# Cross-attention layer followed by a top-3 mixture-of-experts with shared experts

A Trainium2 kernel in raw Bass, and a series of changes to it. Each change is traced through the code, then its result is given.

The kernel first runs eight batches of 16-head cross-attention as a software pipeline: every engine walks `steps`, and PE, ACT, DVE, Pool and SP hand buffers to each other through counted semaphores. DVE then ranks each token's top 3 of 15 experts, and Pool scatters the token rows into `slots_dram`, one padded region per expert. A four-turn loop adds the shared experts to `x1_all`, with PE writing `o_bank[k]` and DVE reading it. A `BODIES` loop of 16 turns loads four 128-row tiles each, runs their expert on PE, ACT and DVE, and has Pool scatter the rows to `y_dram`. Some semaphores are seeded by DVE memsets so that the first turn's waits pass.

## The inputs

The reference program's inputs, by name, type and shape:

~~~text
x: float32 [8, 256, 128]
ctx_1024: float32 [8, 256, 128]
L0_xattn_Wq: float32 [128, 128]
L0_xattn_bq: float32 [128]
L0_xattn_Wk: float32 [128, 128]
L0_xattn_bk: float32 [128]
L0_xattn_Wv: float32 [128, 128]
L0_xattn_bv: float32 [128]
L0_xattn_Wo: float32 [128, 128]
L0_xattn_bo: float32 [128]
L0_ffn_gate_w: float32 [15, 128]
L0_ffn_fc1_w: float32 [15, 256, 128]
L0_ffn_fc1_b: float32 [15, 256]
L0_ffn_geglu_mult: float32 [15, 128]
L0_ffn_fc2_w: float32 [15, 128, 128]
L0_ffn_fc2_b: float32 [15, 128]
L0_ffn_s_fc1_w: float32 [512, 128]
L0_ffn_s_fc1_b: float32 [512]
L0_ffn_s_geglu_mult: float32 [256]
L0_ffn_s_fc2_w: float32 [128, 256]
L0_ffn_s_fc2_b: float32 [128]
~~~

## The kernel

This version passes the check below. Parts that the changes do not touch are left out, as marked.

~~~python
from contextlib import ExitStack
import numpy as np
import concourse.bass as bass
from concourse import mybir
F32 = mybir.dt.float32
BF16 = mybir.dt.bfloat16
I32 = mybir.dt.int32
U32 = mybir.dt.uint32
ACT = mybir.ActivationFunctionType
ALU = mybir.AluOpType
AX = mybir.AxisListType
P = 128
BATCHES, SEQ, D = 8, 256, 128
HEADS = 16
HD = D // HEADS
QT = SEQ // P
TILES = BATCHES * QT
E, TOPK, F, FS = 15, 3, 128, 256
SHARED = FS // F
EA = E + SHARED
SCALE = float(HD) ** -0.5
EPS = 1e-5
MASKED = -3.0e38
BANK = 512
GROUPS = 12
BURSTS = 6
TOPW = E + 1 + 8
T = BATCHES * SEQ
ROW = D + 2
REGION = T + P
UNIT = REGION // P
UNROLL = 4
SLOT_TILES = -(-(T * TOPK // P + E - 1) // UNROLL) * UNROLL
BODIES = SLOT_TILES // UNROLL
CHUNKS = 4
ROUNDS = [(0, 16)]
IOTAS = 10
TABLES = 3
NOBODY = 1.0e6
Q_ROWS = [(0, 0, 3), (3, 0, 2), (5, 0, 1)]
K_ROWS = [(0, 0, 1), (1, 0, 1), (2, 0, 1), (3, 1, 1), (4, 1, 1), (5, 2, 1)]
QX_ROWS = [(0, 0, 2), (2, 0, 1)]
KX_ROWS = [(0, 0, 1), (1, 0, 1), (2, 1, 1)]
M_ROW = 6 * HD
S_SLOTS = [(0, 2), (2, 4), (4, 6), (6, 8), (8, 10), (10, 11), (11, 12)] + [(12, 12)] * 5
class Batch:
    def __init__(self, c, turn=None):
        self.c, self.turn = c, turn
    def __add__(self, n):
        return Batch(self.c + n, self.turn)
    @property
    def real(self):
        return 0 <= self.c < BATCHES
    @property
    def par(self):
        return self.c % 2
    def val(self, per, k):
        v = per * self.c + k
        return v if self.turn is None else self.turn * (2 * per) + v
    def half(self, per, k):
        v = per * (self.c // 2) + k
        return v if self.turn is None else self.turn * per + v
    def tile(self, width):
        v = self.c * width
        return v if self.turn is None else self.turn * (2 * width) + v
def steps(eng, step):
    for c in range(-3, 1):
        step(Batch(c))
    with eng.Fori(0, 2) as turn:
        step(Batch(1, turn))
        step(Batch(2, turn))
    for c in range(5, BATCHES + 1):
        step(Batch(c))
def head_of(r, i, j):
    return 8 * r + 2 * j + i
def build(nc, ins, out):
    with ExitStack() as ctx:
        def sb(name, shape, dt=F32):
            return ctx.enter_context(nc.sbuf_tensor(name, shape, dt))
        def ps(name):
            return ctx.enter_context(nc.psum_tensor(name, [P, BANK], F32))
        def sem(name):
            return ctx.enter_context(nc.semaphore(name))
        s_bank = [ps("s_bank0"), ps("s_bank1")]
        t_bank = [ps("t_bank0"), ps("t_bank1")]
        o_bank = [ps("o_bank0"), ps("o_bank1")]
        m_bank = [ps("m_bank0"), ps("m_bank1")]
        parts_dram = nc.dram_tensor("parts_dram", [2, 2, 3, P, SEQ], BF16).ap()
        slots_dram = nc.dram_tensor("slots_dram", [(E + 1) * REGION, ROW], F32).ap()
        y_dram = nc.dram_tensor("y_dram", [TOPK * T, D], F32).ap()
# ... lines 91 to 215 left out
        x1n_saved = sem("x1n_saved")
        def within(m, first, n, w):
            flat = m[:].rearrange("p h t -> p (h t)").bitcast(F32)
            return flat[:, first:first + n * w].rearrange("p (n w) -> p n w", w=w)
# ... lines 220 to 231 left out
        top_place = sb("top_place", [P, TILES, 8])
        to_slot = sb("to_slot", [P, TILES, TOPK], I32)
        picked = sb("picked", [P, TILES, TOPK, E])
        weight = sb("weight", [P, TILES, TOPK])
        tile_ge = sb("tile_ge", [E, P // HD])
        n_tiles = sb("n_tiles", [E, 1])
        n_tiles_b = sb("n_tiles_b", [E, 1], BF16)
        skip = sb("skip", [E, 1])
        ends = sb("ends", [E, 1])
        passed = sb("passed", [E, 2, SLOT_TILES], BF16)
        tile_e = sb("tile_e", [P, SLOT_TILES], I32)
        tile_row = sb("tile_row", [P, SLOT_TILES])
        tile_row_i = sb("tile_row_i", [P, SLOT_TILES], I32)
        slot_row = sb("slot_row", [P, SLOT_TILES])
        pad_at = sb("pad_at", [P, 16], I32)
        gelu = within(qy[0], 0, 4, SEQ)
        act_ = within(qy[0], 4 * SEQ, 4, SEQ)
        slots = within(qy[1], 0, UNROLL, ROW)
        hb = within(qy[1], UNROLL * ROW, UNROLL, 2 * F)
        sxT = within(ky[0], 0, UNROLL, P)
        ge = within(ky[0], UNROLL * P, UNROLL, F)
        ae = within(ky[0], 2 * UNROLL * P, UNROLL, F)
        aeT = within(ky[0], 3 * UNROLL * P, UNROLL, P)
        ye = within(ky[1], 0, UNROLL, D)
        which_k = sb("which_k", [P, UNROLL])
        home_f = sb("home_f", [P, UNROLL])
        nowhere = sb("nowhere", [P, 1], I32)
        home = sb("home", [P, UNROLL], I32)
        held = sb("held", [P, SLOT_TILES])
        seq = sem("gate_math")
        less_max = sem("less_max")
        exp_gate = sem("exp_gate")
        w2_scaled = sem("w2_scaled")
        iotas = sem("iotas")
        mask_ready = sem("mask_ready")
        ranked = sem("ranked")
        offs_ready = sem("offs_ready")
        tiles_counted = sem("tiles_counted")
        n_ready = sem("n_ready")
        ends_done = sem("ends_done")
        passed_ready = sem("passed_ready")
        tiles_known = sem("tiles_known")
        tables_ready = sem("tables_ready")
        dispatched = sem("dispatched")
# ... lines 276 to 279 left out
        sh_y_done = sem("sh_y_done")
        sh_added = sem("sh_added")
        slot_in = [sem(f"slot_in{u}") for u in range(UNROLL)]
        x_turned = sem("x_turned")
# ... lines 284 to 290 left out
        y_done = sem("y_done")
        home_step = sem("home_step")
        y_ready = sem("y_ready")
        y_taken = sem("y_taken")
# ... lines 295 to 301 left out
        def reg_values(src, engine, top, why):
            return nc.values_load_multi_w_load_instructions(src, engines=[engine], min_val=0, max_val=top,
                                                            skip_runtime_bounds_check_because=why)[1]
        def rows(dram, par, which, first, n):
            return dram[par, which, first:first + n].rearrange("r (d h) t -> (r d) (h t)", h=HEADS)
        block = ctx.enter_context(nc.Block())
        @block.sync
        def _(sp):
# ... lines 310 to 322 left out
            def store_part(par, r):
                sp.dma_start(parts_dram[par, :, r].rearrange("k p t -> p k t"),
                             parts[par][:, r]).then_inc(parts_out[par], 16)
            def load(dst, which, table, par, done):
                for row, first, n in table:
                    sp.dma_start(dst[row * HD:(row + n) * HD].rearrange("p h t -> p (h t)"),
                                 rows(parts_dram, par, which, first, n)).then_inc(done, 16)
            def step(b):
                if (b + 1).real:
                    c, par = b + 1, (b + 1).par
                    if (b + -1).real:
                        sp.wait_ge(t_done, (b + -1).val(GROUPS, GROUPS))
                    else:
                        sp.wait_ge(y_zeroed, 4)
                    sp.wait_ge(parts_out[par], c.half(48, 48))
                    load(qy[par], 0, Q_ROWS, par, y_load[par])
                    load(ky[par], 1, K_ROWS, par, y_load[par])
                if (b + 3).real:
                    if (b + 1).real:
                        sp.wait_ge(v_done, (b + 1).val(1, 1))
                    sp.dma_start(ctxT[(b + 3).par][:], ins["ctxT"][:, bass.ds((b + 3).tile(SEQ), SEQ)]
                                 ).then_inc(ctx_in[(b + 3).par], 16)
                if (b + 2).real:
                    c, par = b + 2, (b + 2).par
                    sp.wait_ge(hi_ready, c.val(1, 1))
                    store_part(par, 0)
                    sp.wait_ge(mid_ready, c.val(1, 1))
                    store_part(par, 1)
                    sp.wait_ge(parts_out[par], c.half(48, 32))
                    if not b.real:
                        sp.wait_ge(x_zeroed, 4)
                    load(qx[par], 0, QX_ROWS, par, x_load[par])
                    load(kx[par], 1, KX_ROWS, par, x_load[par])
                    sp.wait_ge(lo_ready, c.val(1, 1))
                    store_part(par, 2)
                if b.c == -1:
                    sp.dma_start(w1[:], ins["w1T"]).then_inc(ffn_w_in, 16)
                    sp.dma_start(w2[:], ins["w2T"]).then_inc(ffn_w_in, 16)
                    sp.dma_start(b1[:], ins["b1"]).then_inc(ffn_w_in, 16)
                    sp.dma_start(mult[:], ins["mult"]).then_inc(ffn_w_in, 16)
                    sp.dma_start(b1_row[:].rearrange("p e f -> p (e f)"),
                                 ins["b1_row"].partition_broadcast(P)).then_inc(ffn_w_in, 16)
                    sp.dma_start(b2_row[:].rearrange("p e f -> p (e f)"),
                                 ins["b2_row"].partition_broadcast(P)).then_inc(ffn_w_in, 16)
            steps(sp, step)
            sp.wait_ge(iotas, IOTAS)
            sp.dma_start(slots_dram[E * REGION:E * REGION + P, :], pad_rows[:]).then_inc(padded, 16)
            sp.wait_ge(tables_ready, TABLES)
            at = reg_values(pad_at[0:1, 0:E], mybir.EngineType.SP, E * REGION, "a region has room for its rows")
            for e in range(E):
                sp.dma_start(slots_dram[bass.ds(at[e], P), :], pad_rows[:]).then_inc(padded, 16)
            sp.wait_ge(padded, 16 * (E + 1))
            sp.wait_ge(dispatched, 16 * TILES * TOPK)
            with sp.Fori(0, BODIES) as i:
                row = reg_values(tile_row_i[0:1, bass.ds(UNROLL * i, UNROLL)], mybir.EngineType.SP, E * REGION,
                                 "the last region's first row is the maximum")
                for u in range(UNROLL):
                    sp.wait_ge(x_turned, UNROLL * i + u + 1)
                    sp.wait_ge(home_step, 3 * i + 3)
                    sp.dma_start(slots[:, u, :], slots_dram[bass.ds(row[u], P), :]).then_inc(slot_in[u], 16)
            for u in range(UNROLL):
                sp.wait_ge(scattered[u], 16 * (BODIES + 1))
            y_v = y_dram.rearrange("(k t p) d -> k p t d", k=TOPK, p=P)
            n = TILES // CHUNKS
# ... lines 387 to 390 left out
            for c in range(CHUNKS):
                sp.wait_ge(combined, (c + 1) * n * TOPK)
                sp.dma_start(out_v[:, c * n:(c + 1) * n, :], x1_all[:, c * n:(c + 1) * n, :]).then_inc(out_done, 16)
            sp.wait_ge(out_done, 16 * CHUNKS)
        @block.tensor
        def _(pe):
# ... lines 397 to 489 left out
            def on_transposes(b):
                pe.wait_ge(norm_done, b.val(1, 1))
                for t in range(QT):
                    last = nc.tensor.transpose(m_bank[0][:, t * P:(t + 1) * P], on[:, t, :], ident[:])
                last.then_inc(onT_done, 1)
# ... lines 495 to 514 left out
            def x1n_transposes(b):
                pe.wait_ge(x1n_ready, b.val(QT, QT))
                for t in range(QT):
                    last = nc.tensor.transpose(m_bank[1][:, t * P:(t + 1) * P], x1n[:, t, :], ident[:])
                last.then_inc(x1nT_done, 1)
            def gate_logits(b):
                pe.wait_ge(x1nT_evac, b.val(2, 2))
                for t in range(QT):
                    last = mm(m_bank[1][:, 16 * t:16 * t + E], x1nT[:, t * P:(t + 1) * P], gate[:],
                              start=True, stop=True)
                last.then_inc(gate_done, 1)
            pe.wait_ge(consts, 4)
            pe.wait_ge(attn_w_in, 16 * 11)
            def step(b):
                for slot in range(GROUPS):
                    if (b + 1).real:
                        for g in range(*S_SLOTS[slot]):
                            s_group(b + 1, g)
                    if b.real:
                        t_group(b, slot)
                    if slot == 0 and (b + 2).real:
                        xn_transposes(b + 2)
                    if slot == 2 and (b + 2).real:
                        qk_proj(b + 2)
                    if slot == 3 and (b + -1).real:
                        o_transposes(b + -1)
                    if slot == 4 and (b + 1).real:
                        v_proj(b + 1)
                    if slot == 6 and (b + -1).real:
                        on_transposes(b + -1)
                    if slot == 8 and (b + -1).real:
                        out_proj(b + -1)
                    if slot == 9 and (b + 1).real:
                        m_transposes(b + 1)
                    if slot == 10 and (b + -1).real:
                        x1n_transposes(b + -1)
                    if slot == 11 and (b + -1).real:
                        gate_logits(b + -1)
                    if slot == 1 and (b + -1).real:
                        av_burst(b + -1, BURSTS - 1)
                    if slot % 2 and slot >= 3 and b.real:
                        av_burst(b, (slot - 3) // 2)
            steps(pe, step)
            def rank(r):
# ... lines 559 to 562 left out
                for t in range(t1 - 1):
                    lo = max(t + 1, t0)
                    last = mm(view[:, lo - t0:, :], ones[:], mask_e[:, t:t + 1, :].to_broadcast([P, t1 - lo, E]),
                              start=False, stop=True, skip_group_check=True)
                last.then_inc(ranked, 1)
            for r in range(len(ROUNDS)):
# ... lines 569 to 571 left out
            for t in range(TILES):
                last = mm(m_bank[1][:, 16:16 + E], ones[:], mask_e[:, t, :], start=False, stop=True,
                          skip_group_check=True)
            last.then_inc(tiles_counted, 1)
# ... lines 576 to 578 left out
            pe.wait_ge(passed_ready, 1)
            mm(o_bank[1][:, 0:2 * SLOT_TILES], ones[0:E, :], passed[:].rearrange("p a j -> p (a j)"),
               start=True, stop=True).then_inc(tiles_known, 1)
            pe.wait_ge(ffn_w_in, 16 * 6)
            pe.wait_ge(w2_scaled, EA)
            pe.wait_ge(tables_ready, TABLES)
            with pe.Fori(0, BATCHES // 2) as i:
                for k in range(2):
                    xc = x1nT_all[:, bass.ds((2 * i + k) * SEQ, SEQ)]
                    for h in range(SHARED):
                        n = 2 * k + h
                        pe.wait_ge(sh_a, 4 * i + 1)
                        mm(h_bank[n][:, 0:SEQ], w1[:, E + h, 0:F], xc, start=True, stop=True)
                        mm(h_bank[n][:, SEQ:], w1[:, E + h, F:], xc, start=True, stop=True).then_inc(sh_h_done, 1)
                for k in range(2):
                    pe.wait_ge(sh_a, 4 * i + 2 * k + 3)
                    pe.wait_ge(sh_added, 2 * i + k + 1)
                    for t in range(QT):
                        yb = o_bank[k][:, t * P:(t + 1) * P]
                        mm(yb, ones32[:], b2_row[0:1, E, :], start=True, stop=False)
                        for h in range(SHARED):
                            last = mm(yb, act_[:, 2 * k + h, t * P:(t + 1) * P], w2[:, E + h, :],
                                      start=False, stop=(h == SHARED - 1))
                    last.then_inc(sh_y_done, 1)
            pe.wait_ge(sh_added, 2 + BATCHES)
            with pe.Fori(0, BODIES) as i:
                ex = reg_values(tile_e[0:1, bass.ds(UNROLL * i, UNROLL)], mybir.EngineType.PE, E, "counts at most E ends")
                def turn_x(u):
                    pe.wait_ge(slot_in[u], 16 * i + 16)
                    nc.tensor.transpose(m_bank[u // 2][:, (u % 2) * P:(u % 2 + 1) * P], slots[:, u, 0:D], ident[:]).then_inc(x_turned, 1)
                def fc1(u):
                    pe.wait_ge(sxT_evac, 2 * i + u // 2 + 1)
                    mm(h_bank[u][:, 0:2 * F], sxT[:, u, :],
                       w1[:, bass.ds(ex[u], 1), :].rearrange("p o f -> p (o f)"), start=True, stop=True).then_inc(h_done, 1)
                def turn_a(u):
                    pe.wait_ge(a_done, UNROLL * i + u + 1)
                    nc.tensor.transpose(m_bank[u % 2][:, 0:P], ae[:, u, :], ident[:]).then_inc(aT_done, 1)
                def fc2(u):
                    pe.wait_ge(aT_evac, UNROLL * i + u + 1)
                    pe.wait_ge(y_taken, UNROLL * i + u + 1)
                    mm(o_bank[u % 2][:, 0:D], aeT[:, u, :],
                       w2[:, bass.ds(ex[u], 1), :].rearrange("p o f -> p (o f)"), start=True, stop=True).then_inc(y_done, 1)
                for u in range(UNROLL):
                    turn_x(u)
# ... lines 623 to 632 left out
        def _(act):
            act.wait_ge(attn_w_in, 16 * 11)
            def step(b):
                for slot in range(GROUPS):
                    if b.real:
                        g = slot
                        act.wait_ge(t_done, b.val(GROUPS, g + 1))
                        if g >= 4:
                            act.wait_ge(av_done, b.val(BURSTS, (g - 4) // 2 + 1))
                        elif (b + -1).real:
                            act.wait_ge(av_done, b.val(BURSTS, (g - 4) // 2 + 1))
                        nc.scalar.activation(probs[:, g % 4, :], t_bank[g % 2][:], ACT.Exp,
                                             scale=SCALE).then_inc(exp_done, 1)
                    if slot == 0 and (b + 2).real:
                        act.wait_ge(xnT_done, (b + 2).val(1, 1))
                        if (b + 1).real:
                            act.wait_ge(qk_done, (b + 1).val(1, 1))
                        nc.scalar.activation(xnT[:], m_bank[0][:, 0:SEQ], ACT.Identity).then_inc(xnT_evac, 1)
                    if slot == 2 and (b + 2).real:
                        act.wait_ge(qk_done, (b + 2).val(1, 1))
                        if (b + 1).real:
                            act.wait_ge(rest_ready, (b + 1).val(1, 1))
                        for k, bias in enumerate((bq, bk)):
                            nc.scalar.activation(qk32[:, k, :], m_bank[1][:, k * SEQ:(k + 1) * SEQ], ACT.Identity,
                                                 bias=bias[:]).then_inc(qk_evac, 1)
                    if slot == 2 and (b + -1).real:
                        act.wait_ge(av_done, (b + -1).val(BURSTS, BURSTS))
                        nc.scalar.activation(o_sb[:], o_bank[(b + -1).par][:], ACT.Identity).then_inc(o_evac, 1)
                    if slot == 6 and (b + -1).real:
                        act.wait_ge(onT_done, (b + -1).val(1, 1))
                        nc.scalar.activation(onT[:], m_bank[0][:, 0:SEQ], ACT.Identity).then_inc(onT_evac, 1)
                    if slot == 9 and (b + 1).real:
                        act.wait_ge(mT_done, (b + 1).val(1, 1))
                        if b.real:
                            act.wait_ge(m_load[b.par], b.half(16, 16))
                        nc.scalar.activation(mT[:], m_bank[0][:].bitcast(BF16)[0:3 * HEADS, 0:SEQ],
                                             ACT.Identity).then_inc(mT_evac, 1)
                        act.wait_ge(mT_evac, (b + 1).val(1, 1))
                        if (b + -1).real:
                            act.wait_ge(t_done, (b + -1).val(GROUPS, GROUPS))
                        else:
                            act.wait_ge(y_zeroed, 4)
                        act.dma_start(qy[(b + 1).par][M_ROW:M_ROW + 3].rearrange("p h t -> p (h t)"),
                                      mT[:]).then_inc(m_load[(b + 1).par], 16)
                    if slot == 10 and (b + -1).real:
                        act.wait_ge(x1nT_done, (b + -1).val(1, 1))
                        for dst in (x1nT[:], x1nT_all[:, bass.ds((b + -1).tile(SEQ), SEQ)]):
                            nc.scalar.activation(dst, m_bank[1][:, 0:SEQ], ACT.Identity).then_inc(x1nT_evac, 1)
                        nc.scalar.activation(rows_all[:, bass.ds((b + -1).tile(QT), QT), 0:D], x1n[:],
                                             ACT.Identity).then_inc(x1n_saved, 1)
# ... lines 683 to 694 left out
                def evac_x(k):
                    act.wait_ge(x_turned, UNROLL * i + 2 * k + 2 + UNROLL)
                    nc.scalar.activation(sxT[:, 2 * k:2 * k + 2, :], m_bank[k][:, 0:2 * P].rearrange("p (u q) -> p u q", u=2),
                                         ACT.Identity).then_inc(sxT_evac, 1)
                def gelu_e(u):
                    act.wait_ge(hb_ready, UNROLL * i + u + 1)
                    nc.scalar.activation(ge[:, u, :], hb[:, u, F:], ACT.Gelu).then_inc(ge_done, 1)
                def evac_a(u):
                    act.wait_ge(aT_done, UNROLL * i + u + 1)
                    nc.scalar.activation(aeT[:, u, :], m_bank[u % 2][:, 0:P], ACT.Identity).then_inc(aT_evac, 1)
# ... lines 705 to 714 left out
        def _(dve):
# ... lines 716 to 732 left out
            def held_by(sem_, value):
                dve.wait_ge(sem_, value)
                nc.vector.memset(flag[:], 0.0).then_inc(flag_set, 1)
# ... lines 736 to 742 left out
            def tiles_of(arr, b):
                return [arr[:, bass.ds(b.tile(QT) + t, 1), :].rearrange("p o d -> p (o d)") for t in range(QT)]
            def step(b):
                for slot in range(GROUPS):
# ... lines 747 to 755 left out
                    if slot == 4 and (b + -1).real:
# ... lines 757 to 761 left out
                        nc.vector.tensor_tensor(
                            on[:].rearrange("p t (g i d) -> p (t g) i d", i=2, d=HD),
                            view[:, :, 0:2 * HD].rearrange("p g (i d) -> p g i d", d=HD),
                            rden[:, :, :, None].to_broadcast([P, QT * 8, 2, HD]), ALU.mult).then_inc(norm_done, 1)
                    if slot == 5 and (b + 1).real:
                        c = b + 1
# ... lines 768 to 772 left out
                        for i in range(2):
                            nc.vector.tensor_tensor(
                                vaug[c.par][:].rearrange("p t (g i) w -> p (t g) (i w)", i=2)[:, :, i * 40:i * 40 + HD],
                                m_bank[1][:, 0:QT * D].rearrange("p (g i d) -> p g i d", i=2, d=HD)[:, :, i, :],
                                bv[:].rearrange("p t (g i d) -> p (t g) i d", i=2, d=HD)[:, :, i, :],
                                ALU.add).then_inc(v_evac, 1)
                    if slot == 6 and (b + 2).real:
                        par = (b + 2).par
# ... lines 781 to 794 left out
                    if slot == 9 and (b + -1).real:
# ... lines 796 to 798 left out
                        nc.vector.tensor_tensor(
                            x1_all[:, bass.ds(c.tile(QT), QT), :], m_bank[1][:, 0:QT * D].rearrange("p (t d) -> p t d", d=D),
                            x_all[:, bass.ds(c.tile(QT), QT), :], ALU.add).then_inc(x1_ready, 1)
# ... lines 802 to 811 left out
                    if slot == 11 and (b + -1).real:
                        c = b + -1
                        dve.wait_ge(gate_done, c.val(1, 1))
                        nc.vector.tensor_copy(logits[:, bass.ds(c.tile(QT), QT), 0:E],
# ... lines 816 to 819 left out
            def chained(ins_):
                ins_.then_inc(seq, 1)
                sq[0] += 1
                dve.wait_ge(seq, sq[0])
            def choose(r):
# ... lines 825 to 828 left out
                def wide(v, w=E):
                    return v[:, ts, None].to_broadcast([P, n, w])
                dve.wait_ge(gate_evac, t1 // QT)
                chained(nc.vector.tensor_reduce(lmax[:, ts], lg, AX.X, ALU.max))
                nc.vector.tensor_tensor(pe_, lg, wide(lmax), ALU.subtract).then_inc(less_max, 1)
                dve.wait_ge(exp_gate, r + 1)
                chained(nc.vector.tensor_reduce(zsum[:, ts], pe_, AX.X, ALU.add))
# ... lines 836 to 853 left out
                dve.wait_ge(ranked, r + 1)
                dve.wait_ge(iotas, IOTAS)
                chained(nc.vector.tensor_tensor(
                    place[:, ts, :], m_bank[0][:, 0:n * E].rearrange("p (t e) -> p t e", e=E),
# ... lines 858 to 865 left out
                chained(nc.vector.tensor_tensor(
                    picked[:, ts], place[:, ts, None, :].to_broadcast([P, n, TOPK, E]),
                    top_place[:, ts, 0:TOPK, None].to_broadcast([P, n, TOPK, E]), ALU.is_equal))
                chained(nc.vector.tensor_tensor(
                    picked[:, ts], picked[:, ts], comb[:, ts, None, :].to_broadcast([P, n, TOPK, E]), ALU.mult))
                nc.vector.tensor_reduce(weight[:, ts, :], picked[:, ts], AX.X, ALU.add)
            for r in range(len(ROUNDS)):
                choose(r)
            dve.wait_ge(tiles_counted, 1)
            chained(nc.vector.tensor_tensor(tile_ge[:], m_bank[1][0:E, 0:16], full[0:E, :], ALU.is_gt))
            chained(nc.vector.tensor_reduce(n_tiles[:], tile_ge[:], AX.X, ALU.add))
            nc.vector.tensor_copy(n_tiles_b[:], n_tiles[:]).then_inc(n_ready, 1)
            nc.vector.tensor_scalar(skip[:], n_tiles[:], -1.0, float(UNIT), ALU.mult, ALU.add)
            nc.vector.scalar_tensor_tensor(out=pad_at[:, 0:E], in0=m_bank[1][:, 16:16 + E], scalar=-1.0, in1=place0[:],
                                           op0=ALU.add, op1=ALU.add).then_inc(tables_ready, 1)
            dve.wait_ge(ends_done, 1)
            chained(nc.vector.tensor_copy(ends[:], o_bank[0][0:E, 0:1]))
            nc.vector.tensor_scalar(passed[:, 0, :], tile_no[0:E, :], ends[:], None, ALU.is_ge)
            nc.vector.tensor_scalar(passed[:, 1, :], tile_no[0:E, :], ends[:], skip[:], ALU.is_ge, ALU.mult
                                    ).then_inc(passed_ready, 1)
            dve.wait_ge(tiles_known, 1)
            nc.vector.tensor_copy(tile_e[:], o_bank[1][:, 0:SLOT_TILES])
            chained(nc.vector.tensor_tensor(tile_row[:], o_bank[1][:, SLOT_TILES:2 * SLOT_TILES], tile_no[:], ALU.add))
            chained(nc.vector.tensor_scalar(tile_row[:], tile_row[:], float(E * UNIT), float(P), ALU.min, ALU.mult))
            nc.vector.tensor_copy(tile_row_i[:], tile_row[:]).then_inc(tables_ready, 1)
            nc.vector.tensor_scalar(slot_row[:], tile_row[:], own[:], None, ALU.add).then_inc(tables_ready, 1)
            dve.wait_ge(ffn_w_in, 16 * 6)
            for e in range(EA):
                nc.vector.tensor_scalar(w2[:, e, :], w2[:, e, :], mult[:, e:e + 1], None, ALU.mult).then_inc(w2_scaled, 1)
            nc.vector.memset(lmax[:, 0:1], 0.0).then_inc(sh_a, 1)
            nc.vector.memset(lmax[:, 1:2], 0.0).then_inc(sh_added, 2)
            nc.vector.memset(lmax[:, 2:3], 0.0).then_inc(x_turned, UNROLL)
            nc.vector.memset(lmax[:, 3:4], 0.0).then_inc(home_step, 3)
            nc.vector.memset(lmax[:, 8:9], 0.0).then_inc(y_taken, 2)
            with dve.Fori(0, BATCHES // 2) as i:
                for n in range(4):
                    dve.wait_ge(sh_gelu, 4 * i + n + 1)
                    nc.vector.scalar_tensor_tensor(out=act_[:, n, :], in0=h_bank[n][:, 0:SEQ], scalar=b1[:, E + n % 2, 0:1],
                                                   in1=gelu[:, n, :], op0=ALU.add, op1=ALU.mult).then_inc(sh_a, 1)
                for k in range(2):
                    dve.wait_ge(sh_y_done, 2 * i + k + 1)
                    tile = x1_all[:, bass.ds((2 * i + k) * QT, QT), :]
                    nc.vector.tensor_tensor(tile, o_bank[k][:, 0:QT * D].rearrange("p (t d) -> p t d", d=D), tile,
                                            ALU.add).then_inc(sh_added, 1)
            with dve.Fori(0, BODIES) as i:
                ex = reg_values(tile_e[0:1, bass.ds(UNROLL * i, UNROLL)], mybir.EngineType.DVE, E, "counts at most E ends")
                def bias1(u):
                    dve.wait_ge(h_done, UNROLL * i + u + 1)
                    nc.vector.tensor_tensor(hb[:, u, :], h_bank[u][:, 0:2 * F],
                                            b1_row[:, bass.ds(ex[u], 1), :].rearrange("p o f -> p (o f)"),
                                            ALU.add).then_inc(hb_ready, 1)
                def geglu(u):
                    dve.wait_ge(ge_done, UNROLL * i + u + 1)
                    nc.vector.tensor_tensor(ae[:, u, :], hb[:, u, 0:F], ge[:, u, :], ALU.mult).then_inc(a_done, 1)
                def bias2(u):
                    dve.wait_ge(y_done, UNROLL * i + u + 1)
                    dve.wait_ge(scattered[u], 16 * i + 16)
                    nc.vector.tensor_tensor(ye[:, u, :], o_bank[u % 2][:, 0:D],
                                            b2_row[:, bass.ds(ex[u], 1), :].rearrange("p o f -> p (o f)"),
                                            ALU.add).then_inc(y_taken, 1)
                    if u == 0:
                        dve.wait_ge(home_step, 3 * i + 6)
                    nc.vector.tensor_copy(home[:, u:u + 1], home_f[:, u:u + 1]).then_inc(y_ready, 1)
                bias1(0)
                bias1(1)
                nc.vector.tensor_tensor(which_k[:], slots[:, :, D + 1], slot_row[:, bass.ds(UNROLL * i, UNROLL)],
                                        ALU.subtract).then_inc(home_step, 1)
                geglu(0)
                dve.wait_ge(home_step, 3 * i + 4)
                nc.vector.tensor_scalar(which_k[:], which_k[:], 1.0, -1.0, ALU.min, ALU.max).then_inc(home_step, 1)
                bias1(2)
                dve.wait_ge(home_step, 3 * i + 5)
                nc.vector.scalar_tensor_tensor(out=home_f[:], in0=which_k[:], scalar=float(T), in1=slots[:, :, D],
                                               op0=ALU.mult, op1=ALU.add).then_inc(home_step, 1)
                geglu(1)
                bias1(3)
                geglu(2)
# ... lines 943 to 947 left out
            for c in range(CHUNKS):
                dve.wait_ge(y_in[c], 16 * TOPK)
                for k in range(TOPK):
                    for t in range(c * n, (c + 1) * n):
                        if k:
                            dve.wait_ge(combined, c * n * TOPK + (k - 1) * n + t - c * n + 1)
                        nc.vector.scalar_tensor_tensor(out=x1_all[:, t, :], in0=y_all[k][:, t, :],
                                                       scalar=weight[:, t, k:k + 1], in1=x1_all[:, t, :],
                                                       op0=ALU.mult, op1=ALU.add).then_inc(combined, 1)
        @block.gpsimd
        def _(pool):
            g = nc.gpsimd
            for k, m in enumerate((ident, identb)):
                g.memset(m[:], 0.0).then_inc(const_zero, 1)
                pool.wait_ge(const_zero, k + 1)
                g.affine_select(out=m[:], in_=m[:], compare_op=ALU.not_equal, fill=1.0, base=0,
                                pattern=[[-1, P]], channel_multiplier=1).then_inc(consts, 1)
            for k, (m, step_, mult_) in enumerate(((mask_s, -1, 1), (mask_t, 1, -1))):
                g.memset(m[:], 0.0).then_inc(const_zero, 1)
                pool.wait_ge(const_zero, k + 3)
                g.affine_select(out=m[:], in_=m[:], compare_op=ALU.is_ge, fill=MASKED, base=0,
                                pattern=[[step_, P]], channel_multiplier=mult_).then_inc(consts, 1)
            g.memset(half[:], -0.5).then_inc(half_ready, 1)
            g.memset(eps[:], EPS).then_inc(half_ready, 1)
            g.memset(zero32[:], 0.0).then_inc(half_ready, 1)
            g.memset(mparts[:], 0.0).then_inc(half_ready, 1)
            for m in (qx[0], kx[0], qx[1], kx[1]):
                g.memset(m[:].rearrange("p h t -> p (h t)").bitcast(F32), 0.0).then_inc(x_zeroed, 1)
            pool.wait_ge(half_ready, 4)
            kw = dict(allow_small_or_imprecise_dtypes=True)
            g.memset(ones[:], 1.0).then_inc(iotas, 1)
            g.memset(ones32[:], 1.0).then_inc(iotas, 1)
            for k, (m, first) in enumerate(((before, -1), (upto, 0))):
                g.memset(m[:], 1.0).then_inc(const_zero, 1)
                pool.wait_ge(const_zero, k + 5)
                g.affine_select(out=m[:], in_=m[:], compare_op=ALU.is_ge, fill=0.0, base=first,
                                pattern=[[1, P]], channel_multiplier=-1).then_inc(iotas, 1)
            g.iota(place0[:], pattern=[[REGION, E]], base=1, channel_multiplier=0, **kw).then_inc(iotas, 1)
            g.iota(full[:], pattern=[[P, SEQ // HEADS]], base=0, channel_multiplier=0, **kw).then_inc(iotas, 1)
            g.iota(tile_no[:], pattern=[[1, SLOT_TILES]], base=0, channel_multiplier=0, **kw).then_inc(iotas, 1)
            g.iota(nowhere[:], pattern=[[1, 1]], base=TOPK * T, channel_multiplier=0).then_inc(iotas, 1)
            g.iota(own[:], pattern=[[1, 1]], base=0, channel_multiplier=1, **kw).then_inc(iotas, 1)
            g.iota(rows_all[:, :, D], pattern=[[P, TILES]], base=T, channel_multiplier=1, **kw).then_inc(const_zero, 1)
            g.memset(pad_rows[:], 0.0).then_inc(const_zero, 1)
            pool.wait_ge(const_zero, 8)
            g.memset(pad_rows[:, D:D + 1], NOBODY).then_inc(iotas, 1)
            def rstd(b, mv, ve, out_, s_mv, s_ve, s_out):
                pool.wait_ge(s_mv, b.val(QT, QT))
                g.tensor_tensor(ve[:], mv[:, :, 1], eps[:], ALU.add).then_inc(s_ve, 1)
                pool.wait_ge(s_ve, b.val(1, 1))
                g.tensor_tensor(out_[:], ve[:], half[:], ALU.pow).then_inc(s_out, 1)
            def cut(r):
                return mparts[:, :, r * HEADS:(r + 1) * HEADS]
            def step(b):
                if b.c == -3:
                    for i in range(2):
                        g.memset(qy[i][:].rearrange("p h t -> p (h t)").bitcast(F32), 0.0).then_inc(y_zeroed, 1)
                        g.memset(vaug[i][:], 0.0).then_inc(v_ones, 1)
                    pool.wait_ge(v_ones, 2)
                    for i in range(2):
                        for k in range(2):
                            v = vaug[i][:].rearrange("p t (g i) w -> p (t g) (i w)", i=2)
                            g.memset(v[:, :, k * 40 + 2 * HD:k * 40 + 2 * HD + 1], 1.0).then_inc(v_ones, 1)
                if (b + 2).real:
                    c = b + 2
                    par = c.par
                    pool.wait_ge(hi_ready, c.val(1, 1))
                    g.tensor_tensor(rest[:], qk32[:], parts[par][:, 0], ALU.subtract).then_inc(rest_ready, 1)
                    pool.wait_ge(mid_ready, c.val(1, 1))
                    g.tensor_tensor(parts[par][:, 2], rest[:], parts[par][:, 1], ALU.subtract).then_inc(lo_ready, 1)
                if (b + 3).real:
                    c = b + 3
                    rstd(c, mv1, ve1, rstd1, ln1_mv, ln1_ve, ln1_rstd)
                if (b + 1).real:
                    c = b + 1
                    pool.wait_ge(s_reduced, c.val(GROUPS, GROUPS))
                    if b.real:
                        pool.wait_ge(mT_done, b.val(1, 1))
                    g.tensor_tensor(cut(0), negm[:], zero32[:], ALU.add).then_inc(mcut, 1)
                    pool.wait_ge(mcut, c.val(3, 1))
                    g.tensor_tensor(mrest[:], negm[:], cut(0), ALU.subtract).then_inc(mcut, 1)
                    pool.wait_ge(mcut, c.val(3, 2))
                    g.tensor_tensor(cut(1), mrest[:], zero32[:], ALU.add).then_inc(mcut, 1)
                    pool.wait_ge(mcut, c.val(3, 3))
                    g.tensor_tensor(cut(2), mrest[:], cut(1), ALU.subtract).then_inc(msplit, 1)
                if (b + 1).real:
                    c = b + 1
                    xs = x_all[:, bass.ds(c.tile(QT), QT), :]
                    pool.wait_ge(xn_ready, c.val(QT, QT))
                    g.tensor_tensor(xs, xs, bo[:], ALU.add).then_inc(xb_ready, 1)
                if (b + -1).real:
                    rstd(b + -1, mv2, ve2, rstd2, ln2_mv, ln2_ve, ln2_rstd)
            pool.wait_ge(attn_w_in, 16 * 11)
            steps(pool, step)
            pool.wait_ge(iotas, IOTAS)
            for r, (t0, t1) in enumerate(ROUNDS):
                pool.wait_ge(offs_ready, r + 1)
                pool.wait_ge(x1n_saved, t1 // QT)
                for t in range(t0, t1):
                    for k in range(TOPK):
                        g.indirect_dma_start(out=slots_dram, out_offset=bass.IndirectOffsetOnAxis(
                            ap=to_slot[:, t, k:k + 1].bitcast(U32), axis=0), in_=rows_all[:, t, :],
                            in_offset=None).then_inc(dispatched, 16)
            for u in range(UNROLL):
                g.indirect_dma_start(out=y_dram, out_offset=bass.IndirectOffsetOnAxis(
                    ap=nowhere[:].bitcast(U32), axis=0), in_=pad_rows[:, 0:D], in_offset=None,
                    bounds_check=TOPK * T - 1, oob_is_err=False).then_inc(scattered[u], 16)
            with pool.Fori(0, BODIES) as i:
                for u in range(UNROLL):
                    pool.wait_ge(y_ready, UNROLL * i + u + 1)
                    g.tensor_tensor(held[:, bass.ds(UNROLL * i + u, 1)], own[:], own[:], ALU.add)
                    g.indirect_dma_start(out=y_dram, out_offset=bass.IndirectOffsetOnAxis(
                        ap=home[:, u:u + 1].bitcast(U32), axis=0), in_=ye[:, u, :], in_offset=None,
                        bounds_check=TOPK * T - 1, oob_is_err=False).then_inc(scattered[u], 16)
_HOST = {
    "x": lambda a: a["x"],
    "ctxT": lambda a: a["ctx_1024"].reshape(BATCHES * SEQ, D).T,
    "WqT": lambda a: by_dim(a["L0_xattn_Wq"]).T,
    "WkT": lambda a: by_dim(a["L0_xattn_Wk"]).T,
    "WvT": lambda a: a["L0_xattn_Wv"].T,
    "WoT": lambda a: a["L0_xattn_Wo"].T,
    "bq": lambda a: by_dim(a["L0_xattn_bq"].reshape(D, 1)),
    "bk": lambda a: by_dim(a["L0_xattn_bk"].reshape(D, 1)),
    "bv": lambda a: a["L0_xattn_bv"].reshape(1, D),
    "bo": lambda a: a["L0_xattn_bo"].reshape(1, D),
    "gateT": lambda a: a["L0_ffn_gate_w"].T,
# ... lines 1074 to 1083 left out
def by_dim(w):
    return w.reshape(HEADS, HD, -1).transpose(1, 0, 2).reshape(D, -1)
def _stack(a, b):
    return np.concatenate([a, b], axis=0)
def kernel(**inputs):
    import concourse.bacc as bacc
    from concourse.bass_utils import run_bass_kernel_spmd
    given = {k: np.asarray(v) for k, v in inputs.items()}
    nc = bacc.Bacc("TRN2", target_bir_lowering=False, num_devices=1)
    arrays, ins = {}, {}
    for name, lay in _HOST.items():
        arrays[f"in_{name}"] = np.ascontiguousarray(lay(given))
        ins[name] = nc.dram_tensor(f"in_{name}", arrays[f"in_{name}"].shape, F32, kind="ExternalInput").ap()
    out = nc.dram_tensor("out", (BATCHES, SEQ, D), F32, kind="ExternalOutput").ap()
# ... lines 1098 to 1101 left out
~~~

## The check

Each version is built for the chip and then run in the instruction-level simulator with its race detector on. The run must end, and the outputs must be finite and agree with the reference within bounds. A version can fail by a data race (a PSUM bank conflict among them), a semaphore race, a deadlock, NaN or inf, wrong values, a read of memory that it has not written, or a refusal by the build. The simulator fills memory that was never written with NaN and refuses most reads of bytes that still belong to an earlier tile.

## Change 1, to the kernel above

~~~diff
--- before.py
+++ after.py
@@ -34,7 +34,7 @@
 BODIES = SLOT_TILES // UNROLL
 CHUNKS = 4
 ROUNDS = [(0, 16)]
-IOTAS = 10
+IOTAS = 9
 TABLES = 3
 NOBODY = 1.0e6
 Q_ROWS = [(0, 0, 3), (3, 0, 2), (5, 0, 1)]
@@ -592,7 +592,7 @@
                         mm(h_bank[n][:, SEQ:], w1[:, E + h, F:], xc, start=True, stop=True).then_inc(sh_h_done, 1)
                 for k in range(2):
                     pe.wait_ge(sh_a, 4 * i + 2 * k + 3)
-                    pe.wait_ge(sh_added, 2 * i + k + 1)
+                    pe.wait_ge(sh_added, 2 * i + k)
                     for t in range(QT):
                         yb = o_bank[k][:, t * P:(t + 1) * P]
                         mm(yb, ones32[:], b2_row[0:1, E, :], start=True, stop=False)
~~~

The change sets `IOTAS` to 9 while leaving every increment of `iotas` in place, and lowers PE's `sh_added` wait to `2 * i + k`. Two things are to be checked: whether `pad_rows` is fully written before SP's DMAs read it, and whether DVE's add of the previous turn has finished reading `o_bank[k]` before PE overwrites it.

Pool raises `iotas` ten times, in the order `ones`, `ones32`, `before`, `upto`, `place0`, `full`, `tile_no`, `nowhere`, `own`, and last the `NOBODY` memset of `pad_rows`. A count of 9 covers all but that memset. SP, however, reaches its `iotas` wait after `steps(sp, step)`, where batch 7 made it wait for `lo_ready` at 8. Pool raises `lo_ready` inside its own `step`, behind the memset. The Trainium skill ("GPSIMD Engine Reference") states that a core begins an instruction once its share of the preceding one is finished and that completion takes all eight cores, so `pad_rows` is whole before SP's DMAs read it.

`sh_added` is seeded with 2, so DVE's add of turn i - 1 for bank k brings it to 2 * i + k + 1, one more than PE now asks. The line above asks for `sh_a` at 4 * i + 2 * k + 3. With a seed of 1 and four increments a turn, that is DVE's product n = 2 * k + 1 of turn i. Both adds of turn i - 1 stand ahead of it in the Vector engine's strict FIFO, so `o_bank[k]` has been read.

Verdict: it passes the check.

Result: the version passed the check.

## Change 2, on top of change 1

~~~diff
--- before.py
+++ after.py
@@ -592,7 +592,7 @@
                         mm(h_bank[n][:, SEQ:], w1[:, E + h, F:], xc, start=True, stop=True).then_inc(sh_h_done, 1)
                 for k in range(2):
                     pe.wait_ge(sh_a, 4 * i + 2 * k + 3)
-                    pe.wait_ge(sh_added, 2 * i + k)
+                    pe.wait_ge(sh_added, 2 * i + k + 1)
                     for t in range(QT):
                         yb = o_bank[k][:, t * P:(t + 1) * P]
                         mm(yb, ones32[:], b2_row[0:1, E, :], start=True, stop=False)
~~~

The change raises PE's wait on `sh_added` in the shared-expert loop from `2 * i + k` to `2 * i + k + 1`, with `IOTAS` staying at 9. Two things are to be checked: whether `sh_added` reaches the awaited count on every turn without needing PE's later work, and whether `pad_rows` is fully written before SP's DMAs read it.

DVE seeds `sh_added` with 2 before the loop, and each of the two adds in a turn raises it by 1. In turn 0 PE asks for 1 and 2, which the seed meets. In turn 1 it asks for 3 and 4, the counts left by turn 0's adds for k = 0 and k = 1. Those adds wait for `sh_y_done` at 1 and 2, raised by the matmuls PE issued in turn 0. In general the count 2 * i + k + 1 comes from the add of turn i - 1 for the same bank, whose only input from PE is work PE has already issued. The highest request in the loop is 8, and the adds carry the count to 10, so PE is never held by its own later work.

The ninth increment of `iotas` belongs to `own`, and the tenth to the memset of `pad_rows[:, D:D + 1]`. Before its `iotas` wait, SP has waited in `step` for `lo_ready`, up to 8 for batch 7. Pool issues each of those subtractions after the memset. Every Pool core takes instructions in FIFO order, and a subtraction completes only when all eight cores have, so the memset has landed.

Verdict: it passes the check.

Result: the version passed the check.

## Change 3, on top of change 1

~~~diff
--- before.py
+++ after.py
@@ -34,7 +34,7 @@
 BODIES = SLOT_TILES // UNROLL
 CHUNKS = 4
 ROUNDS = [(0, 16)]
-IOTAS = 9
+IOTAS = 10
 TABLES = 3
 NOBODY = 1.0e6
 Q_ROWS = [(0, 0, 3), (3, 0, 2), (5, 0, 1)]
~~~

The change raises `IOTAS` from 9 to 10 and leaves PE's `sh_added` wait at `2 * i + k`. Two things are to be checked: whether Pool's increments bring `iotas` to 10 before any engine's wait on it must end, and whether DVE's add of the previous turn has finished reading `o_bank[k]` before PE overwrites it.

Ten Pool instructions increment `iotas`: two memsets of ones, two `affine_select` calls, the five iotas `place0`, `full`, `tile_no`, `nowhere` and `own`, and the memset of `pad_rows[:, D:D + 1]`. All of them precede `steps(pool, step)`. The waits among and before them are on `const_zero`, up to 8, and `half_ready`, at 4. Pool supplies both: `const_zero` gains 2 for the identities, 2 for the masks, 2 for `before` and `upto`, and 1 each for `rows_all` and the zeroed `pad_rows`. Pool therefore reaches 10 without help from another engine, and its own `iotas` wait comes later, after its steps.

For `o_bank[0]` in turn 1, PE asks for `sh_added` at 2, which the seed alone meets. It also asks for `sh_a` at 7. The seed gives 1, turn 0 brings 5, and the products n = 0 and n = 1 of turn 1 bring 7. DVE issues those two products after both adds of turn 0, and its queue is strict FIFO, so the adds have read their banks. For `o_bank[1]` the count is 9, two products further on. The same two counts rise by 4 each turn.

Verdict: it passes the check.

Result: the version passed the check.

## Change 4, on top of change 3

~~~diff
--- before.py
+++ after.py
@@ -257,7 +257,7 @@
         home_f = sb("home_f", [P, UNROLL])
         nowhere = sb("nowhere", [P, 1], I32)
         home = sb("home", [P, UNROLL], I32)
-        held = sb("held", [P, SLOT_TILES])
+        held = sb("held", [P, 1])
         seq = sem("gate_math")
         less_max = sem("less_max")
         exp_gate = sem("exp_gate")
@@ -1055,7 +1055,7 @@
             with pool.Fori(0, BODIES) as i:
                 for u in range(UNROLL):
                     pool.wait_ge(y_ready, UNROLL * i + u + 1)
-                    g.tensor_tensor(held[:, bass.ds(UNROLL * i + u, 1)], own[:], own[:], ALU.add)
+                    g.tensor_tensor(held[:], own[:], own[:], ALU.add)
                     g.indirect_dma_start(out=y_dram, out_offset=bass.IndirectOffsetOnAxis(
                         ap=home[:, u:u + 1].bitcast(U32), axis=0), in_=ye[:, u, :], in_offset=None,
                         bounds_check=TOPK * T - 1, oob_is_err=False).then_inc(scattered[u], 16)
~~~

The change shrinks `held` from `SLOT_TILES` columns to one and has Pool write that same column before every scatter in the `BODIES` loop. Two things are to be checked: whether each Pool write to `held` is ordered after the previous one, and whether each scatter reads `home` and `ye` only after the matching `y_ready` increment.

The statement `g.tensor_tensor(held[:], own[:], own[:], ALU.add)` has no `then_inc`, and 16 turns of four make 64 writes to one column. Between the writes for u = 0 and u = 1 of turn 0 stand a scatter that raises `scattered[0]` and a wait for `y_ready` at 2. DVE raises `y_ready` in `bias2(1)`, after waiting for `y_done` at 2 and `scattered[1]` at 16. The latter is met by the scatter of `nowhere` that Pool issued before the loop, and the former comes from PE's `fc2(1)`. Neither count reports that the write for u = 0 has completed.

The second write to `held` is thus unordered after the first, a write-after-write race. The Trainium skill ("GPSIMD Engine Reference") says consecutive Pool instructions are no barrier between cores. Each core, though, writes its own 16 partitions in turn, and the value is always twice `own`, so a chip would not be harmed; the detector's rule is what is broken.

`home` and `ye` are sound: the copy into `home` follows the `ye` add in DVE's strict FIFO and raises the `y_ready` that Pool awaits.

Verdict: it fails with a data race.

Result: the version failed with a data race.

~~~text
RaceCondition: Single-core race (core 0)
WRITE(held) without proper synchronization with prior op WRITE(held) which is Pool instruction #184, but this WRITE is only synchronized with Pool instructions through #131.
Prior Instruction I-3896 :  PL TensorTensor wait:S[y_ready]>=R[Pool_tmp_3893] out=[dt.float32@held_set:[[1, 128], [1, 1]]] in=[dt.float32@own_set:[[1, 128], [1, 1]], dt.float32@own_set:[[1, 128], [1, 1]]] op=AluOpType.add 
Current Instruction I-3903 :  PL TensorTensor wait:S[y_ready]>=R[Pool_tmp_3900] out=[dt.float32@held_set:[[1, 128], [1, 1]]] in=[dt.float32@own_set:[[1, 128], [1, 1]], dt.float32@own_set:[[1, 128], [1, 1]]] op=AluOpType.add 
~~~
